# A change to a kernel

A Trainium2 kernel in raw Bass. Each change is traced through the code before it is run; then its result is given, and at the end why.

## The inputs

From the reference program:

~~~python
kernel_name = 'mk_adaln_ffn_d1_seqx_r4_4a0a41'
~~~

The reference program's inputs, by name, type and shape:

~~~text
x: float32 [2, 1024, 256]
cond_1024: float32 [2, 256]
L0_cond_Wx: float32 [256, 256]
L0_cond_Wh: float32 [256, 256]
L0_cond_b: float32 [256]
L0_ffn_gate_w: float32 [8, 256]
L0_ffn_wg: float32 [8, 1024, 256]
L0_ffn_wu: float32 [8, 1024, 256]
L0_ffn_wd: float32 [8, 256, 1024]
~~~

## The kernel

This version passes the check below. Parts that the changes do not touch are left out, as marked.

~~~python
from contextlib import ExitStack
import concourse.bass as bass
from concourse import mybir
F32 = mybir.dt.float32
F16 = mybir.dt.float16
I32 = mybir.dt.int32
ALU = mybir.AluOpType
ACT = mybir.ActivationFunctionType
AX = mybir.AxisListType
P = 128
SCALE = 16.0
NEG = -3.0e38
PAD = 8
TURN_ROWS_AT = (3, 4)
TANH_AT, RANK_AT, X_HI_AT = 12, 14, 16
LEAD = 3
TICKS = 19
FIRST = 32
START, PERIOD, HALF_T = 208 + FIRST, 24, 12
R = 64
WIDE, WIDE_FIRST = 30, 6
FRONT_AT = range(FIRST + 25, FIRST + 121, 12)
UNITS, FIRST_UNITS, FIRST_STEPS = 14, 24, 6
SILU_AT, HI_AT = (2, 8), (5, 11)
MUL_AT, LO_AT = (4, 10), (6, 0)
YT_AT, WEIGH_AT, X_OUT_AT = 12, (15, 18), (21, 22)
Y_TURN_AT, X_TURN_AT = (13, 14), (19, 20)
SLICE_AT, TAKE_AT, SHIFT_AT, PASS_AT = (7, 8, 9, 11), 19, (13, 14), 15
ADD_AT, SCATTER_AT = (16, 22), (0, 6, 12)
EXTRA = 2
LAST_SCATTERS = (-6, -1)
def build(nc, xT, x, h0T, wx, wh, bias, gateT, w_all, tok0, out):
    B, T, D = x.shape
    H = wh.shape[0]
    E = gateT.shape[2]
    KC = H // P
    TOK = B * T
    STEPS = P // B
    N = T + FIRST
    NBLK = -(-N // STEPS)
    WCOL = w_all.shape[2]
    INNER = WCOL // (3 * KC)
    IC = INNER // P
    HC = IC // 2
    GU = KC * 2 * INNER
    QW = HC * R
    CHUNK = 512
    NCH = E * WCOL // CHUNK
    RING = 4
    REGION = TOK + P
    ROWP = H + PAD
    RT = 22
    NPAIR = (N - START) // PERIOD
    DYN = NPAIR + EXTRA
    J = E // 2
    W = 2 * TOK // R + J
    WL = W + 1
    BIG = 1.0e6
    SEEDS = -(-STEPS // 3) * 2 * B
# ... lines 60 to 62 left out
    rows_dram = nc.dram_tensor("expert_rows", (E * REGION, ROWP), F32, kind="Internal").ap()
    rows_by_expert = rows_dram.rearrange("(e s) c -> s e c", e=E)
    w_cols = w_all.rearrange("p e c -> p (e c)")
    def pair_of(n):
        return divmod(n - START, PERIOD)
    def busy_act(n):
        p, o = pair_of(n)
        if p < -1 or (p == -1 and o not in X_OUT_AT):
            return False
        return o % HALF_T in SILU_AT + HI_AT or o in X_OUT_AT + WEIGH_AT + (YT_AT,)
    def rows_at(blk):
        return [tt for tt in range(5, STEPS) if not busy_act(blk * STEPS + tt)][:4]
    def late(blk):
        return max(1, rows_at(blk)[3] + 1 - RANK_AT)
    def first(blk):
        return 0 if blk else FIRST
    def x_hi_at(blk):
        if blk == 0:
            return FIRST + 3
        copies = rows_at(blk)
        at = [tt for tt in range(X_HI_AT, STEPS) if tt not in copies and not busy_act(blk * STEPS + tt)][0]
        assert at + 2 + 36 <= STEPS - LEAD
        return at
    def scatter_steps(blk):
        n = blk * STEPS + TICKS + 1 + late(blk)
        if blk == NBLK - 1:
            return [max(n, N + k) for k in LAST_SCATTERS]
        return [m for m in range(n, n + 2 * PERIOD) if (m - START) % PERIOD in SCATTER_AT][:2]
    def count_step(blk):
        return scatter_steps(blk)[0] - 1 if blk == NBLK - 1 else scatter_steps(blk)[1] - 3
    def scattered(groups):
        return 32 * groups
    def halves(blk):
        return 1 if blk == 1 else 0 if blk == NBLK else None
    def slice_step(p):
        return START + (p - 1) * PERIOD + SLICE_AT[0]
    def counted(p):
        n = slice_step(p)
        return sum(count_step(blk) < n for blk in range(1, NBLK))
    with ExitStack() as ctx:
        def sb(name, shape, dt):
            return ctx.enter_context(nc.sbuf_tensor(name, shape, dt))
        def ps(name, shape, dt):
            return ctx.enter_context(nc.psum_tensor(name, shape, dt))
        def sem(name):
            return ctx.enter_context(nc.semaphore(name))
# ... lines 109 to 113 left out
        ident16 = sb("ident16", [P, P], F16)
# ... lines 115 to 144 left out
        st = sb("st", [P, 8], F32)
        slot = sb("slot", [P, 2], I32)
        tok = sb("tok", [P, 1], F32)
        rows = sb("rows", [P, 2, ROWP], F32)
        rows16 = rows[:, :, 0:H].bitcast(F16)
        meta = rows[:, :, H:H + 2]
        pad = sb("pad", [P, ROWP], F32)
        trash = sb("trash", [P, 1], F32)
        have = sb("have", [P, E], F32)
# ... lines 154 to 173 left out
        which = sb("which", [1, WL], I32)
# ... lines 175 to 186 left out
        hid = arena[:, 0:2 * QW]
# ... lines 188 to 193 left out
        wx_sb = stage[:, 2, :].rearrange("p (k n) -> p k n", k=2)
        gate_sb = stage[:, 1, 0:2 * E].rearrange("p (k e) -> p k e", k=2)
        bank = [ps(f"bank{n}", [P, 512], F32) for n in range(8)]
        xw = bank[0:3]
        p_g, p_u = bank[3], bank[4]
        p_y = bank[5][:, 0:H]
        p_x = bank[5][:, 256:512].bitcast(F16)
        p_yT = bank[6]
        misc = bank[7]
        p_rows = misc[:, 0:H].bitcast(F16)
        p_lg = misc[:, 0:E]
        p_rank = misc[:, 256:256 + E]
        p_cnt = misc[:, 320:320 + E]
        s_wx = sem("wx_and_bias_in")
        s_wh = sem("wh_in")
        s_h0 = sem("h0_in")
        s_gate = sem("gate_and_tokens_in")
        s_x = sem("x_in")
        s_st = [sem(f"stage_in{n}") for n in range(RING)]
# ... lines 213 to 229 left out
        s_rows = sem("rows_copied")
# ... lines 231 to 250 left out
        s_sil = sem("silu_done")
        s_hid = sem("hidden_done")
# ... lines 253 to 261 left out
        def preact(n):
            blk, t = divmod(n, STEPS)
            c = blk % 2 * P + t // 3 * 2 * B
            return xw[n % 3][:, c:c + 2 * B]
        def state_at(n):
            blk, t = divmod(n, STEPS)
            return blk % 2, B * t
        def h32_at(n):
            return xw[(n + 1) % 3][:, 2 * P:2 * P + 2 * B]
        def made_before(n):
            return n - FIRST + 1 + min(n, N - LEAD) - FIRST
        def seeds(n):
            blk, t = divmod(n, STEPS)
            return blk < NBLK - 1 and t - first(blk) < 3
        def two(first, second):
            step = second.offset - first.offset
            if step < 0:
                return None
            rows, cols = first.ap
            return bass.AP(first.tensor, first.offset, [list(rows), [step, 2], list(cols)])
        def fixed(v):
            return isinstance(v, int)
        def wide(p):
            return fixed(p) and p < WIDE
        def expert(p, half):
            return (p + WIDE_FIRST) % E if wide(p) else 2 * (p % (E // 2)) + half
        def parts(p):
            return p if wide(p) else 2 * p - WIDE
        LISTED, ENDS = 13, 10
        def end_of(eng, j):
            return eng.value_load(ends[0:1, j:j + 1], min_val=1 + j, max_val=W) + DYN
        def end_of_all(eng):
            eng.wait_ge(s_ls, ENDS)
            return end_of(eng, J - 1)
        def split_of(blk, tt):
            n = blk * STEPS + tt - 4 - FIRST
            return n if 0 <= n < 2 * NCH else None
        def half_stage(n):
            return stage[:, n // 2 % RING, (n % 2) * CHUNK // 2:(n % 2 + 1) * CHUNK // 2]
        @block.sync
        def _(sp):
# ... lines 303 to 306 left out
            sp.dma_start(gate_sb, gateT).then_inc(s_gate, 16)
            sp.dma_start(tok[:], tok0).then_inc(s_gate, 16)
            def load_x(blk):
                sp.wait_ge(s_xlo, blk)
                sp.dma_start(xt, xT[:, :, blk * P:(blk + 1) * P]).then_inc(s_x, 16)
            def load_chunk(c):
                if c >= RING:
                    sp.wait_ge(s_cl, 2 * (c - RING + 1))
                sp.dma_start(stage[:, c % RING], w_cols[:, c * CHUNK:(c + 1) * CHUNK]).then_inc(s_st[c % RING], 16)
            def load_pair(p, groups):
                sp.wait_ge(s_sc, scattered(groups))
                sp.wait_ge(s_row, p + 1 if fixed(p) else set_count)
                if not fixed(p) or p > 0:
                    sp.wait_ge(s_xtp, 2 * p if fixed(p) else turned_count)
                    sp.wait_ge(s_tk, 3 * p if fixed(p) else taken_count)
                for half in range(2):
                    row = sp.value_load(row_now[0:1, half:half + 1], min_val=0, max_val=E * REGION - R)
                    sp.dma_start(xrow[half * R:(half + 1) * R, :], rows_dram[bass.ds(row, R), :]).then_inc(s_xrow, 16)
# ... lines 325 to 365 left out
        def _(pe):
            def xw_mm(blk, r, n):
                m, k = n // 6, n // 3 % 2
                w, xpart = ((wx_hi, x_hi), (wx_hi, x_lo), (wx_lo, x_hi))[n % 3]
                t0 = (r - blk * STEPS) % 3
                steps = len(range(t0, STEPS, 3))
                c = blk % 2 * P
                dst = xw[r][:, c:c + P].rearrange("p (t c b) -> p t c b", c=2, b=B)[:, 0:steps, m, :]
                mv = xpart[:, k, :].rearrange("p (t b) -> p t b", b=B)[:, t0:STEPS:3, :]
                return pe.matmul(dst, w[:, k, m * P:(m + 1) * P], mv, start=False, stop=False, skip_group_check=True)
            def next_xw(blk, tt):
# ... lines 377 to 381 left out
                if 0 <= n < 36 // each:
                    for k in range(each):
                        mm = xw_mm(blk + 1, (blk * STEPS + tt + 2) % 3, n // 3 * each + k)
                    if n == 36 // each - 1:
                        mm.then_inc(s_xw, 1)
                    return each
                return 0
            def product(out, w, m, k, moving):
                return pe.matmul(out, w[:, k, m * P:(m + 1) * P], moving, start=False, stop=False,
                                 skip_group_check=True)
            def before(n, m):
                return preact(n)[:, B * m:B * m + B]
            def col(part, n, k):
                i, c = state_at(n)
                return part[:, i, k, c:c + B]
            def ahead(n, ws):
                for w in ws:
                    for m in range(2):
                        for k in range(2):
                            mm = product(before(n, m), w, m, k, col(hi, n - 1, k))
                mm.then_inc(s_zh, 1)
            def state_products(n):
                leads = n + LEAD < N
# ... lines 405 to 407 left out
                for m in range(2):
                    for k in range(2):
# ... lines 410 to 415 left out
                        else:
                            mm = product(to, wh_hi, m, k, mv)
                mm.then_inc(s_pre, 1)
            def low_weights(n):
                for m in range(2):
                    for k in range(2):
                        mm = product(before(n, m), wh_lo, m, k, col(hi, n - 1, k))
                if seeds(n - 2):
                    mm.then_inc(s_zh, 1)
            def logits(i, g):
                if g > 0:
                    pe.wait_ge(s_cnt, g)
                else:
                    pe.wait_ge(s_prep, 5)
                n = 0
                for k in range(2):
                    for hp, gp in ((hi, gate_hi), (hi, gate_lo), (lo, gate_hi)):
                        mm = pe.matmul(p_lg, hp[:, i, k, :], gp[:, k, :], start=(n == 0), stop=(n == 5))
                        n += 1
                mm.then_inc(s_lg, 1)
            def turn_rows(i, g, part):
                pe.wait_ge(s_rt, g * RT + 1)
                src = lo if part else hi
                for k in range(2):
                    c = part * H + k * P
                    mm = pe.transpose(p_rows[:, c:c + P], src[:, i, k, :], ident16[:])
                mm.then_inc(s_tr, 1)
            def ranks(i, g):
                pe.wait_ge(s_rows, g * 4 + 4)
                pe.wait_ge(s_rt, g * RT + 13)
                pe.matmul(p_rank, tri[:], chosen[:], start=True, stop=False)
                pe.matmul(p_rank, all1[:], seen[:, i, :], start=False, stop=True)
                pe.matmul(p_cnt, all1[:], seen[:, 1 - i, :], start=False, stop=True,
                          skip_group_check=True).then_inc(s_rk, 1)
            def route(i, g, tt):
                blk = g + 1
                if tt == 0:
                    logits(i, g)
                    return 6
                if tt in TURN_ROWS_AT:
                    turn_rows(i, g, TURN_ROWS_AT.index(tt))
                    return 4
                if tt == RANK_AT + late(blk):
                    ranks(i, g)
                    return 3
                return 0
            def turn_x(p, part):
                if part == 0:
                    pe.wait_ge(s_xrow, 32 * (p + 1))
                    if not fixed(p) or p > 1:
                        pe.wait_ge(s_y, parts(p - 1))
                for c in range(KC * part, KC * part + KC):
                    mm = pe.transpose(p_x[:, c * P:(c + 1) * P], xrow16[:, c * P:(c + 1) * P], ident16[:])
                mm.then_inc(s_xtp, 1)
            def turn_y(p, m):
                if m == 0:
                    pe.wait_ge(s_yt, p + 1)
                    pe.wait_ge(s_xt, 2 * p + 4)
                mm = pe.transpose(p_y[:, m * P:(m + 1) * P], yT[:, m * P:(m + 1) * P], ident32[:])
                if m == 1:
                    mm.then_inc(s_yb, 1)
            def gate_up(p, half, e, up, g, n0, n1):
                q = 2 * p + half
                if n0 == 0:
                    if not up and g == 0 and half == 0:
                        pe.wait_ge(s_xt, 2 * p + 2)
                    if not fixed(q) or q or g:
                        pe.wait_ge(s_hid if up else s_sil, 2 * q + g)
                xs = x_Tb if fixed(p) and p % 2 else x_Ta
                dst = p_u if up else p_g
                cols, each = (P, HC // 2) if wide(p) else (R, HC)
                first = (2 * half + g) * each if wide(p) else g * each
                at = g * QW
                for n in range(n0, n1):
                    c, k = n // (3 * KC), n // 3 % KC
                    w, xpart = ((w_hi, k), (w_hi, KC + k), (w_lo, k))[n % 3]
                    col = k * 2 * INNER + up * INNER + (first + c) * P
                    mm = pe.matmul(dst[:, at + c * cols:at + (c + 1) * cols], w[:, e, col:col + P],
                                   xs[:, xpart, 0:P] if wide(p) else xs[:, xpart, half * R:(half + 1) * R],
                                   start=(n % (3 * KC) == 0), stop=(n % (3 * KC) == 3 * KC - 1), skip_group_check=True)
                if n1 == each * 3 * KC:
                    mm.then_inc(s_u if up else s_g, 1)
            def down(p, half, e, g, n0, n1):
                q = 2 * p + half
                if n0 == 0:
                    if half == 0 and g == 0 and (not fixed(p) or p):
                        pe.wait_ge(s_yt, p)
                    pe.wait_ge(s_hlo, 2 * q + g + 1)
                cols, each = (P, HC // 2) if wide(p) else (R, HC)
                first = (2 * half + g) * each if wide(p) else g * each
                opens = g == 0 and (half == 0 or not wide(p))
                closes = g == 1 and (half == 1 or not wide(p))
                for n in range(n0, n1):
                    c, m = n // 6, n // 3 % 2
                    w, part = ((w_hi, hT_hi), (w_hi, hT_lo), (w_lo, hT_hi))[n % 3]
                    a = m * P if wide(p) else m * P + half * R
                    col = GU + (first + c) * H + m * P
                    mm = pe.matmul(p_yT[:, a:a + cols], w[:, e, col:col + P],
                                   part[half][:, g * QW + c * cols:g * QW + (c + 1) * cols], start=(opens and n == 0),
                                   stop=(closes and n % 6 == 5 and c == each - 1), skip_group_check=True)
                if n1 == each * 6:
                    mm.then_inc(s_d, 1)
            def keep_warm(dst, n):
                while n > 0:
                    pe.matmul(dst[:, 0:min(n, 4) * R], wh_hi[:, 0, 0:P], wh_hi_cols[:, 0:min(n, 4) * R],
                              start=False, stop=True, skip_group_check=True)
                    n -= 4
            def heavy(n):
                return pair_of(n)[1] in Y_TURN_AT + X_TURN_AT or (n >= STEPS and n % STEPS in (0,) + TURN_ROWS_AT)
# ... lines 525 to 542 left out
            def free_cols(o):
                part = o % HALF_T // 2
                if part in (2, 5):
                    return p_yT[:, 2 * P:4 * P]
                dst = p_u if part in (1, 4) else p_g
                return dst[:, 0:QW] if part // 3 else dst[:, QW:2 * QW]
# ... lines 549 to 571 left out
            for r in range(3):
                mm = pe.matmul(xw[r][:, 0:2 * P].rearrange("p (a c) -> p a c", a=2), all1[:],
                               all1[:].unsqueeze(1).to_broadcast([P, 2, P]), start=True, stop=True,
                               skip_group_check=True)
            mm.then_inc(s_bits, 1)
            for n in range(15):
                pe.matmul(bank[(3, 4, 6)[n % 3]][:].rearrange("p (a c) -> p a c", a=4), all1[:],
# ... lines 579 to 583 left out
            for r in range(3):
                for n in range(12):
                    mm = xw_mm(0, r, n)
            mm.then_inc(s_xw, 1)
            pe.wait_ge(s_whi, 2)
            pe.wait_ge(s_prep, 3)
# ... lines 590 to 592 left out
                ahead(n, (wh_hi, wh_lo) if n < FIRST + 2 else (wh_hi,))
            for n in range(FIRST, N):
                step(n // STEPS, n // STEPS % 2, n % STEPS)
            ALL = HC * 6
            def finish_pair(p, e):
                for g in range(2):
                    down(p, 1, e, g, 0, ALL)
            def both(p, half, e, g):
                for up in range(2):
                    gate_up(p, half, e, up, g, 0, ALL)
            def whole_pair(p, j, between=None):
                ea, eb = 2 * j, 2 * j + 1
                both(p, 0, ea, 0)
                for m in range(2):
                    turn_y(p - 1, m)
                both(p, 0, ea, 1)
                both(p, 1, eb, 0)
                if between is not None:
                    between()
                both(p, 1, eb, 1)
                for g in range(2):
                    down(p, 0, ea, g, 0, ALL)
                for part in range(2):
                    turn_x(p + 1, part)
                finish_pair(p, eb)
            g = NBLK - 1
            pe.wait_ge(s_next, made_before(N))
            logits(g % 2, g)
            finish_pair(NPAIR - 1, expert(NPAIR - 1, 1))
            for part in range(2):
                turn_rows(g % 2, g, part)
# ... lines 624 to 626 left out
            def load_ends():
                pe.wait_ge(s_ls, ENDS)
                three = pe.value_load(ends2[0:1, 1:2], min_val=1, max_val=(W << 16) + (W << 8) + W)
                last = end_of(pe, J - 1)
                for j, reg in enumerate(ends_of):
                    if j:
                        pe.reg_alu(reg, three, 8 * j, ALU.logical_shift_right)
                        pe.reg_alu(reg, reg, 255, ALU.bitwise_and)
                    else:
                        pe.reg_alu(reg, three, 255, ALU.bitwise_and)
                    to.append(pe.snap(reg, donate=True, min_val=1 + j, max_val=W) + DYN)
                to.append(last)
# ... lines 639 to 647 left out
        def _(act):
            def copy_rows(g, n):
                act.wait_ge(s_tr, g * 2 + 2)
                if n == 0 and g > 0:
                    act.wait_ge(s_sc, scattered(g))
                cols = slice((n % 2) * H, (n % 2 + 1) * H)
                act.copy(rows16[:, n // 2, cols], p_rows[:, cols]).then_inc(s_rows, 1)
            def tanh_weight(g):
                act.wait_ge(s_rt, g * RT + 10)
                act.activation(st[:, 6:7], st[:, 5:6], ACT.Tanh, scale=0.5 / SCALE).then_inc(s_tanh, 1)
            def x_out(p, part):
                act.wait_ge(s_xtp, 2 * p + 2)
                if not fixed(p):
                    act.wait_ge(s_u, 4 * p)
                elif p > 1:
                    act.wait_ge(s_u, 4 * p - 4)
                xs = x_Tb if fixed(p) and p < DYN and p % 2 else x_Ta
                act.copy(xs[:, KC * part:KC * (part + 1), :].rearrange("p c t -> p (c t)"),
                         p_x[:, KC * part * P:KC * (part + 1) * P]).then_inc(s_xt, 1)
            def silu(p, half, g):
                q = 2 * p + half
                act.wait_ge(s_g, 2 * q + g + 1)
                if not fixed(q) or q:
                    act.wait_ge(s_hlo, 2 * q + g - 1)
                act.activation(hid[:, g * QW:(g + 1) * QW], p_g[:, g * QW:(g + 1) * QW],
                               ACT.Silu, scale=1 / SCALE).then_inc(s_sil, 1)
            def hidden_hi(p, half, g):
                q = 2 * p + half
                act.wait_ge(s_hid, 2 * q + g + 1)
                if not fixed(q) or q > 1:
                    act.wait_ge(s_d, 2 * q + g - 3)
                act.copy(hT_hi[half][:, g * QW:(g + 1) * QW], hid[:, g * QW:(g + 1) * QW]).then_inc(s_hhi, 1)
            def copy_yT(p):
                act.wait_ge(s_d, 4 * p + 4)
                if not fixed(p) or p:
                    act.wait_ge(s_yb, p)
                act.copy(yT, p_yT[:, 0:2 * P]).then_inc(s_yt, 1)
            def weigh(p, half):
                if half == 0:
                    act.wait_ge(s_yb, p + 1)
                    act.wait_ge(s_yb, p + 1)
                act.wait_ge(s_mt, 2 * parts(p) + 2 * half + 2)
                part = slice(0, P) if wide(p) else slice(half * R, (half + 1) * R)
                act.activation(y_sb[part, :], p_y[part, :], ACT.Copy,
                               scale=weight_now[part, 0:1]).then_inc(s_y, 1)
            def split(n):
                c, cols = n // 2, slice(n * CHUNK // 2, (n + 1) * CHUNK // 2)
                act.wait_ge(s_st[c % RING], 16 * (c // RING + 1))
                act.activation(w_hi_cols[:, cols], half_stage(n), ACT.Copy, scale=SCALE).then_inc(s_ch, 1)
            def hi_of(n, made):
                i, c = state_at(n)
                src = preact(n).rearrange("p (c b) -> p c b", c=2)
                act.activation(hi[:, i, :, c:c + B], src, ACT.Tanh, scale=1 / SCALE).then_inc(made, 1)
            def step(blk, i, tt):
                n = blk * STEPS + tt
# ... lines 703 to 705 left out
                act.wait_ge(s_pre, n - FIRST + 1)
                act.activation(h32_at(n), preact(n), ACT.Tanh, scale=1 / SCALE).then_inc(s_h32, 1)
                if n + LEAD < N:
                    hi_of(n + LEAD, s_next)
# ... lines 710 to 737 left out
            act.wait_ge(s_wx, 32)
            act.activation(wx_hi, wx_sb, ACT.Copy, scale=SCALE).then_inc(s_whi, 1)
            act.wait_ge(s_x, 16)
            act.copy(x_hi, xt).then_inc(s_xhi, 1)
            act.wait_ge(s_wh, 16)
            act.activation(wh_hi[:], wh_sb, ACT.Copy, scale=SCALE).then_inc(s_whi, 1)
            act.wait_ge(s_h0, 16)
            act.copy(hi[:, 0, :, R - B:R], h0[:]).then_inc(s_hi, 1)
            for n in range(FIRST, FIRST + LEAD):
                act.wait_ge(s_zh, n - FIRST + 1)
                hi_of(n, s_hi)
            for n in range(FIRST, N):
                step(n // STEPS, n // STEPS % 2, n % STEPS)
            def nothing(n):
                pass
            def whole_pair(p, between=nothing):
                silu(p, 0, 0)
                between(0)
                hidden_hi(p, 0, 0)
                silu(p, 0, 1)
                between(1)
                weigh(p - 1, 0)
                hidden_hi(p, 0, 1)
                silu(p, 1, 0)
                weigh(p - 1, 1)
                between(2)
                hidden_hi(p, 1, 0)
                silu(p, 1, 1)
                hidden_hi(p, 1, 1)
                for part in range(2):
                    x_out(p + 1, part)
                copy_yT(p)
            g = NBLK - 1
            def rows_and_weight(n):
                if n < 2:
                    copy_rows(g, 2 * n)
                    copy_rows(g, 2 * n + 1)
                else:
                    tanh_weight(g)
            copy_yT(NPAIR - 1)
            whole_pair(NPAIR, rows_and_weight)
            for p in range(NPAIR + 1, DYN):
                whole_pair(p)
            end = end_of_all(act)
            with act.Fori(DYN, end) as p:
                whole_pair(p)
            for half in range(2):
                weigh(end - 1, half)
        @block.vector
        def _(v):
            def present(g):
                return here[:, 0:1] if g == 0 else here[:, 1:2] if g == NBLK - 1 else None
            def route(i, g, tick):
                def done(k):
                    v.wait_ge(s_rt, g * RT + k)
                def op(o):
                    o.then_inc(s_rt, 1)
                if tick == 1:
                    v.wait_ge(s_lg, g + 1)
                    op(v.tensor_copy(lg[:], p_lg))
                if tick == 3:
                    done(1)
                    op(v.tensor_reduce(st[:, 0:1], lg[:], AX.X, ALU.max))
                if tick == 4:
                    done(2)
                    op(v.scalar_tensor_tensor(out=pick[:], in0=lg[:], scalar=st[:, 0:1], in1=rev[:],
                                              op0=ALU.is_equal, op1=ALU.mult))
                if tick == 5:
                    done(3)
                    op(v.tensor_reduce(st[:, 4:5], pick[:], AX.X, ALU.max))
                if tick == 6:
# ... lines 809 to 841 left out
                if tick == 15:
                    v.wait_ge(s_rk, g + 1)
                    done(13)
                    op(v.tensor_tensor(rank[:], p_rank, base[:], ALU.add))
                if tick == 16:
                    done(14)
                    op(v.tensor_tensor_reduce(pick[:], oh1[:], rank[:], 1.0, 0.0, ALU.mult, ALU.add, st[:, 2:3]))
                if tick == 17:
                    done(15)
                    op(v.tensor_tensor_reduce(pick[:], oh2[:], rank[:], 1.0, 0.0, ALU.mult, ALU.add, st[:, 3:4]))
                    v.wait_ge(s_tanh, g + 1)
                    if g > 0:
                        v.wait_ge(s_sc, scattered(g))
                    op(v.tensor_scalar(meta[:, 0, 1:2], st[:, 6:7], 0.5 / SCALE, 0.5 / SCALE, ALU.mult, ALU.add))
                if tick == 18:
                    op(v.tensor_scalar(meta[:, 1, 1:2], st[:, 6:7], -0.5 / SCALE, 0.5 / SCALE, ALU.mult, ALU.add))
                    op(v.tensor_copy(meta[:, :, 0:1], tok[:].unsqueeze(1).to_broadcast([P, 2, 1])))
                if tick == 19:
                    done(19)
                    op(v.tensor_scalar(tok[:], tok[:], float(STEPS), None, ALU.add))
                    v.wait_ge(s_rows, g * 4 + 4)
                    part = st if halves(g + 1) is None else st[halves(g + 1) * R:(halves(g + 1) + 1) * R]
                    for k in range(2):
                        op(v.tensor_copy(slot[0:part.shape[0], k:k + 1], part[:, 2 + k:3 + k]))
            def count(g):
                v.wait_ge(s_rk, g + 1)
                v.tensor_tensor(have[:], p_cnt, base[:], ALU.add).then_inc(s_cnt, 1)
            def make_slice(p, k, es=None):
                if es is None:
                    es = slice(expert(p, 0), expert(p, 1) + 1)
                begin, limit = taken[:, es], have[:, es]
                if wide(p):
                    begin, limit = begin.to_broadcast([P, 2]), limit.to_broadcast([P, 2])
                if k == 0:
# ... lines 876 to 879 left out
                    if fixed(p):
                        v.wait_ge(s_cnt, NBLK if p == DYN else NBLK - 1 if p > NPAIR else counted(p))
                    v.scalar_tensor_tensor(out=upto2[:], in0=begin, scalar=float(P if wide(p) else R), in1=limit,
                                           op0=ALU.add, op1=ALU.min).then_inc(s_sl, 1)
                elif k == 1:
                    v.wait_ge(s_sl, 5 * p + 1)
                    if wide(p):
                        v.tensor_tensor(row_now[:], upto2[0:1, :], row_off[:], ALU.add).then_inc(s_row, 1)
                    else:
                        v.tensor_scalar(row_now[:], upto2[0:1, :], -float(R), None, ALU.add).then_inc(s_row, 1)
                    v.tensor_tensor(pos2[:], upto2[:], in_wide[:] if wide(p) else in_half[:], ALU.add).then_inc(s_sl, 1)
                elif k == 2:
                    v.wait_ge(s_sl, 5 * p + 2)
                    v.tensor_tensor(val2[:], pos2[:], begin, ALU.is_ge).then_inc(s_sl, 1)
                else:
                    v.wait_ge(s_sl, 5 * p + 3)
                    v.tensor_reduce(valid[:], val2[:], AX.X, ALU.add).then_inc(s_sl, 1)
                    v.tensor_copy(taken[:, es], upto2[:, 0:1] if wide(p) else upto2[:]).then_inc(s_sl, 1)
            def whole_slice(p, es=None):
                for k in range(4):
                    make_slice(p, k, es)
            def listed_slice(p):
                j = v.value_load(which[0:1, bass.ds(p - DYN, 1)], min_val=0, max_val=J - 1)
                whole_slice(p, bass.ds(j * 2, 2))
            def make_list(k):
                e3 = early[:, 0:J * J].rearrange("p (i j) -> p i j", i=J)
                if k == 0:
                    v.wait_ge(s_cnt, NBLK)
                    v.wait_ge(s_sl, 5 * DYN)
                    o = v.scalar_tensor_tensor(out=need[:], in0=have[:], scalar=float(R - 1), in1=taken[:],
# ... lines 910 to 929 left out
                elif k == 9:
                    o = v.scalar_tensor_tensor(out=ends2[:, 1:2], in0=ends[:, 2:3], scalar=16, in1=ends2[:, 0:1],
                                               op0=ALU.logical_shift_left, op1=ALU.bitwise_or)
                elif k == 10:
                    o = v.tensor_tensor(past[:], hcol[:].unsqueeze(2).to_broadcast([1, WL, J - 1]),
                                        upto[0:1, 0:J - 1].unsqueeze(1).to_broadcast([1, WL, J - 1]), ALU.is_ge)
                elif k == 11:
                    o = v.tensor_reduce(pair_at[:], past[:], AX.X, ALU.add)
                elif k == 12:
                    o = v.tensor_copy(which[:], pair_at[:])
                o.then_inc(s_ls, 1)
            def times_up(p, half, g):
                q = 2 * p + half
                v.wait_ge(s_sil, 2 * q + g + 1)
                v.wait_ge(s_u, 2 * q + g + 1)
                part = hid[:, g * QW:(g + 1) * QW]
                v.scalar_tensor_tensor(out=part, in0=p_u[:, g * QW:(g + 1) * QW], scalar=1 / SCALE, in1=part,
                                       op0=ALU.mult, op1=ALU.mult).then_inc(s_hid, 1)
            def hidden_lo(p, half, g):
                q = 2 * p + half
                v.wait_ge(s_hhi, 2 * q + g + 1)
                cols = slice(g * QW, (g + 1) * QW)
                v.tensor_tensor(hT_lo[half][:, cols], hid[:, cols], hT_hi[half][:, cols],
                                ALU.subtract).then_inc(s_hlo, 1)
            def take(p):
                v.wait_ge(s_xrow, 32 * (p + 1))
                v.tensor_scalar(off_row[:], xrow[:, H:H + 1], trash[:, 0:1], None, ALU.subtract).then_inc(s_tk, 1)
                if not fixed(p) or p:
                    v.wait_ge(s_mv, p)
                v.tensor_copy(meta_in[:, 1:2], xrow[:, H + 1:H + 2]).then_inc(s_tk, 1)
                v.wait_ge(s_tk, 3 * p + 1)
                v.wait_ge(s_sl, 5 * p + 4)
                v.scalar_tensor_tensor(out=meta_in[:, 0:1], in0=off_row[:], scalar=valid[:, 0:1], in1=trash[:],
                                       op0=ALU.mult, op1=ALU.add).then_inc(s_tk, 1)
            def pass_on(p):
                v.wait_ge(s_tk, 3 * p + 3)
                if not fixed(p) or p:
                    v.wait_ge(s_mt, 2 * parts(p))
                v.tensor_copy(meta_mid[:], meta_in[:]).then_inc(s_mv, 1)
            def shift(p, half):
                v.wait_ge(s_mv, p + 1)
                if wide(p):
                    if p:
                        v.wait_ge(s_scat, 16 * parts(p))
                    v.tensor_copy(place_wide[:], meta_mid[:, 0:1]).then_inc(s_mt, 1)
                    v.tensor_copy(weight_now[:], meta_mid[:, 1:2]).then_inc(s_mt, 1)
                    return
                alone = fixed(p) and wide(p - 1)
                v.wait_ge(s_scat, 16 * parts(p) if alone else 16 * parts(p) - 16 + 16 * half)
                part = slice(half * R, (half + 1) * R)
                v.tensor_copy(place_now[:, half:half + 1], meta_mid[part, 0:1]).then_inc(s_mt, 1)
                v.tensor_copy(weight_now[part, :], meta_mid[part, 1:2]).then_inc(s_mt, 1)
            def split(n):
                v.wait_ge(s_ch, n + 1)
                cols = slice(n * CHUNK // 2, (n + 1) * CHUNK // 2)
                v.scalar_tensor_tensor(out=w_lo_cols[:, cols], in0=half_stage(n), scalar=SCALE,
                                       in1=w_hi_cols[:, cols], op0=ALU.mult, op1=ALU.subtract).then_inc(s_cl, 1)
            def tile(p, o):
                half, w = divmod(o, HALF_T)
# ... lines 989 to 1039 left out
            v.tensor_scalar(seed, b_sb[:].unsqueeze(1).unsqueeze(3).to_broadcast([P, SEEDS // (2 * B), 2, B]),
                            SCALE, None, ALU.mult).then_inc(s_prep, 1)
            v.wait_ge(s_prep, 1)
            v.wait_ge(s_bits, 1)
# ... lines 1044 to 1046 left out
            v.scalar_tensor_tensor(out=wx_lo, in0=wx_sb, scalar=SCALE, in1=wx_hi,
                                   op0=ALU.mult, op1=ALU.subtract).then_inc(s_prep, 1)
            v.wait_ge(s_xhi, 1)
            v.tensor_tensor(x_lo, xt, x_hi, ALU.subtract).then_inc(s_xlo, 1)
            v.wait_ge(s_whi, 2)
            v.scalar_tensor_tensor(out=wh_lo[:], in0=wh_sb, scalar=SCALE, in1=wh_hi[:],
                                   op0=ALU.mult, op1=ALU.subtract).then_inc(s_prep, 1)
            v.wait_ge(s_hi, 1)
            v.tensor_tensor(lo[:, 0, :, R - B:R], h0[:], hi[:, 0, :, R - B:R], ALU.subtract).then_inc(s_next, 1)
            v.wait_ge(s_gate, 32)
            v.tensor_scalar(gate_hi[:], gate_sb, SCALE, None, ALU.mult).then_inc(s_prep, 1)
            v.wait_ge(s_prep, 4)
            v.scalar_tensor_tensor(out=gate_lo[:], in0=gate_sb, scalar=SCALE, in1=gate_hi[:],
                                   op0=ALU.mult, op1=ALU.subtract).then_inc(s_prep, 1)
            v.wait_ge(s_cp, 5)
            v.wait_ge(s_padc, 4)
            v.tensor_copy(in_half[0:R, 0:1], hrow[0:R, 0:1]).then_inc(s_c, 1)
            v.tensor_scalar(in_wide[0:R, 0:1], hrow[0:R, 0:1], -float(R), None, ALU.add).then_inc(s_c, 1)
            v.tensor_scalar(in_wide[R:P, 1:2], hrow[R:P, 0:1], -float(R), None, ALU.add).then_inc(s_c, 1)
            v.tensor_scalar(in_half[R:P, 1:2], hrow[R:P, 0:1], -float(R), None, ALU.add).then_inc(s_c, 1)
            v.tensor_copy(taken[:], base[:]).then_inc(s_c, 1)
            v.wait_ge(s_c, 7)
            for n in range(FIRST, N):
                step(n // STEPS, n // STEPS % 2, n % STEPS)
            def nothing(n):
                pass
            def whole_pair(p, jobs=nothing):
                times_up(p, 0, 0)
                shift(p - 1, 0)
                jobs(0)
                hidden_lo(p, 0, 0)
                jobs(1)
                times_up(p, 0, 1)
                jobs(2)
                hidden_lo(p, 0, 1)
                jobs(3)
                times_up(p, 1, 0)
                shift(p - 1, 1)
                pass_on(p)
                jobs(4)
                hidden_lo(p, 1, 0)
                times_up(p, 1, 1)
                jobs(5)
                hidden_lo(p, 1, 1)
                take(p + 1)
                jobs(6)
            def lists(k0, k1):
                for k in range(k0, k1):
                    make_list(k)
            g = NBLK - 1
            route(g % 2, g, 1)
            hidden_lo(NPAIR - 1, 1, 1)
            for tick in range(3, 14):
                route(g % 2, g, tick)
            def count_and_place(n):
                if n == 5:
                    count(g)
                    for tick in (15, 16, 17):
                        route(g % 2, g, tick)
                if n == 6:
                    route(g % 2, g, 18)
                    route(g % 2, g, 19)
                    lists(0, 1)
                    whole_slice(DYN, slice(0, 2))
            def list_pairs(n):
                if n >= 1:
                    lists((1, 2, 3, 4, 5, 9)[n - 1], (2, 3, 4, 5, 9, LISTED)[n - 1])
            whole_pair(NPAIR, count_and_place)
            whole_pair(NPAIR + 1, list_pairs)
            end = end_of_all(v)
            v.wait_ge(s_ls, LISTED)
            with v.Fori(DYN, end) as p:
                listed_slice(p + 1)
                whole_pair(p)
            for half in range(2):
                shift(end - 1, half)
        @block.gpsimd
        def _(pool):
            def iota(out, pattern, base_, mult=0):
                return pool.iota(out, pattern, base=base_, channel_multiplier=mult,
                                 allow_small_or_imprecise_dtypes=True)
# ... lines 1128 to 1140 left out
            pool.wait_ge(s_cp, 4)
            pool.tensor_copy(ident16[:], ident32[:]).then_inc(s_cp, 1)
            iota(hrow[:], [[0, 1]], -R, 1)
            iota(trash[:], [[0, 1]], TOK, 1).then_inc(s_padc, 1)
# ... lines 1145 to 1149 left out
            def pin_to(n):
                p, o = pair_of(n)
                half, w = divmod(o, HALF_T)
                chunk = split_of(n // STEPS, n % STEPS)
                if p >= 0 and w in HI_AT:
                    pool.wait_ge(s_hhi, 2 * (2 * p + half) + HI_AT.index(w) + 1)
                elif chunk is not None:
                    pool.wait_ge(s_ch, chunk + 1)
                else:
                    pool.wait_ge(s_h32, n - FIRST)
            def scatter_rows(blk, k, at=None):
                half = halves(blk)
                rows_in = rows[:, k, :] if half is None else rows[half * R:(half + 1) * R, k, :]
                if at is not None:
                    pin_to(at - 1)
                pool.wait_ge(s_rt, RT * blk)
                pool.indirect_dma_start(rows_dram, bass.IndirectOffsetOnAxis(ap=slot[0:rows_in.shape[0], k:k + 1], axis=0),
                                        rows_in, None).then_inc(s_sc, 16)
            def add_half(p, half, weighed, added, s=s_scat):
                if fixed(weighed):
                    pool.wait_ge(s_y, weighed)
                    pool.wait_ge(s_acc, 32)
                else:
                    pool.wait_ge(s_acc, 32)
                    pool.wait_ge(s_y, weighed)
                pool.wait_ge(s_scat, added)
                part = slice(half * R, (half + 1) * R)
                pool.indirect_dma_start(out, bass.IndirectOffsetOnAxis(ap=place_now[:, half:half + 1], axis=0),
                                        y_sb[part, :], None, compute_op=ALU.add).then_inc(s, 16)
            def add_static(p, half):
                if not wide(p):
                    add_half(p, half, parts(p) + half + 1, 16 * parts(p) + 16 * half)
                elif half == 0:
                    pool.wait_ge(s_y, parts(p) + 1)
                    pool.wait_ge(s_acc, 32)
                    pool.wait_ge(s_scat, 16 * parts(p))
                    pool.indirect_dma_start(out, bass.IndirectOffsetOnAxis(ap=place_wide[:, 0:1], axis=0),
                                            y_sb[:], None, compute_op=ALU.add).then_inc(s_scat, 16)
            for n in range(FIRST, N):
                blk, tt = divmod(n, STEPS)
                p, o = pair_of(n)
                if blk and n in scatter_steps(blk):
                    scatter_rows(blk, scatter_steps(blk).index(n), n)
                if p >= 1 and o in ADD_AT:
                    add_static(p - 1, ADD_AT.index(o))
            add_static(NPAIR - 1, 0)
            for k in range(2):
                scatter_rows(NBLK, k)
            add_static(NPAIR - 1, 1)
            for p in range(NPAIR, DYN - 1):
                for half in range(2):
                    add_static(p, half)
            end = end_of_all(pool)
            weighed = pool.alloc_register("weighed_count")
            added = pool.alloc_register("added_count")
            pool.reg_mov(weighed, parts(DYN - 1) + 1)
            pool.reg_mov(added, 16 * parts(DYN - 1))
# ... lines 1207 to 1215 left out
def kernel(x, cond_1024, L0_cond_Wx, L0_cond_Wh, L0_cond_b, L0_ffn_gate_w, L0_ffn_wg, L0_ffn_wu, L0_ffn_wd):
# ... lines 1217 to 1224 left out
    def chunks(m):
        return np.ascontiguousarray(m.reshape(kc, P, *m.shape[1:]).swapaxes(0, 1))
# ... lines 1227 to 1242 left out
    args = [nc.dram_tensor(k, v.shape, mybir.dt.from_np(v.dtype), kind="ExternalInput").ap() for k, v in arrays.items()]
    out = nc.dram_tensor("out", (b * t + P, d), F32, kind="ExternalOutput").ap()
# ... lines 1245 to 1248 left out
~~~

## The check

Each version is built for the chip and then run in the instruction-level simulator with its race detector on. The run must end, and the outputs must be finite and agree with the reference within bounds. A version can fail by a data race, a semaphore race, a deadlock, NaN or inf, wrong values, a read of memory that it has not written, or a refusal by the build. The simulator fills memory that was never written with NaN and refuses most reads of bytes that still belong to an earlier tile.

## Change 1, to the kernel above

~~~diff
--- before.py
+++ after.py
@@ -91,9 +91,9 @@
     def count_step(blk):
         return scatter_steps(blk)[0] - 1 if blk == NBLK - 1 else scatter_steps(blk)[1] - 3
     def scattered(groups):
-        return 32 * groups
-    def halves(blk):
-        return 1 if blk == 1 else 0 if blk == NBLK else None
+        return 32 * groups - 16 * (groups == NBLK)
+    def rows_made(g):
+        return 4 * g + (2 if g == NBLK - 1 else 4)
     def slice_step(p):
         return START + (p - 1) * PERIOD + SLICE_AT[0]
     def counted(p):
@@ -200,6 +200,10 @@
         p_x = bank[5][:, 256:512].bitcast(F16)
         p_yT = bank[6]
         misc = bank[7]
+        def product_bank(up, g, late):
+            if late and g:
+                return bank[up]
+            return p_u if up else p_g
         p_rows = misc[:, 0:H].bitcast(F16)
         p_lg = misc[:, 0:E]
         p_rank = misc[:, 256:256 + E]
@@ -438,10 +442,14 @@
                 src = lo if part else hi
                 for k in range(2):
                     c = part * H + k * P
-                    mm = pe.transpose(p_rows[:, c:c + P], src[:, i, k, :], ident16[:])
+                    if g < NBLK - 1:
+                        mm = pe.transpose(p_rows[:, c:c + P], src[:, i, k, :], ident16[:])
+                        continue
+                    for half in range(2):
+                        mm = pe.transpose(p_rows[half * R:(half + 1) * R, c:c + P], src[:, i, k, 0:R], ident16[:])
                 mm.then_inc(s_tr, 1)
             def ranks(i, g):
-                pe.wait_ge(s_rows, g * 4 + 4)
+                pe.wait_ge(s_rows, rows_made(g))
                 pe.wait_ge(s_rt, g * RT + 13)
                 pe.matmul(p_rank, tri[:], chosen[:], start=True, stop=False)
                 pe.matmul(p_rank, all1[:], seen[:, i, :], start=False, stop=True)
@@ -474,15 +482,17 @@
                 mm = pe.transpose(p_y[:, m * P:(m + 1) * P], yT[:, m * P:(m + 1) * P], ident32[:])
                 if m == 1:
                     mm.then_inc(s_yb, 1)
-            def gate_up(p, half, e, up, g, n0, n1):
+            def gate_up(p, half, e, up, g, n0, n1, late=False):
                 q = 2 * p + half
                 if n0 == 0:
                     if not up and g == 0 and half == 0:
                         pe.wait_ge(s_xt, 2 * p + 2)
-                    if not fixed(q) or q or g:
+                    if late and not (fixed(q) and q == 2 * NPAIR):
+                        pe.wait_ge(s_hid if up else s_sil, 2 * q + g - 1)
+                    elif q or g:
                         pe.wait_ge(s_hid if up else s_sil, 2 * q + g)
                 xs = x_Tb if fixed(p) and p % 2 else x_Ta
-                dst = p_u if up else p_g
+                dst = product_bank(up, g, late)
                 cols, each = (P, HC // 2) if wide(p) else (R, HC)
                 first = (2 * half + g) * each if wide(p) else g * each
                 at = g * QW
@@ -599,16 +609,16 @@
                     down(p, 1, e, g, 0, ALL)
             def both(p, half, e, g):
                 for up in range(2):
-                    gate_up(p, half, e, up, g, 0, ALL)
+                    gate_up(p, half, e, up, g, 0, ALL, True)
             def whole_pair(p, j, between=None):
                 ea, eb = 2 * j, 2 * j + 1
                 both(p, 0, ea, 0)
                 for m in range(2):
                     turn_y(p - 1, m)
+                if between is not None:
+                    between()
                 both(p, 0, ea, 1)
                 both(p, 1, eb, 0)
-                if between is not None:
-                    between()
                 both(p, 1, eb, 1)
                 for g in range(2):
                     down(p, 0, ea, g, 0, ALL)
@@ -664,12 +674,12 @@
                 xs = x_Tb if fixed(p) and p < DYN and p % 2 else x_Ta
                 act.copy(xs[:, KC * part:KC * (part + 1), :].rearrange("p c t -> p (c t)"),
                          p_x[:, KC * part * P:KC * (part + 1) * P]).then_inc(s_xt, 1)
-            def silu(p, half, g):
+            def silu(p, half, g, late=False):
                 q = 2 * p + half
                 act.wait_ge(s_g, 2 * q + g + 1)
                 if not fixed(q) or q:
                     act.wait_ge(s_hlo, 2 * q + g - 1)
-                act.activation(hid[:, g * QW:(g + 1) * QW], p_g[:, g * QW:(g + 1) * QW],
+                act.activation(hid[:, g * QW:(g + 1) * QW], product_bank(0, g, late)[:, g * QW:(g + 1) * QW],
                                ACT.Silu, scale=1 / SCALE).then_inc(s_sil, 1)
             def hidden_hi(p, half, g):
                 q = 2 * p + half
@@ -751,28 +761,27 @@
             def nothing(n):
                 pass
             def whole_pair(p, between=nothing):
-                silu(p, 0, 0)
+                silu(p, 0, 0, True)
                 between(0)
                 hidden_hi(p, 0, 0)
-                silu(p, 0, 1)
+                silu(p, 0, 1, True)
                 between(1)
                 weigh(p - 1, 0)
                 hidden_hi(p, 0, 1)
-                silu(p, 1, 0)
+                silu(p, 1, 0, True)
                 weigh(p - 1, 1)
                 between(2)
                 hidden_hi(p, 1, 0)
-                silu(p, 1, 1)
+                silu(p, 1, 1, True)
                 hidden_hi(p, 1, 1)
                 for part in range(2):
                     x_out(p + 1, part)
                 copy_yT(p)
             g = NBLK - 1
             def rows_and_weight(n):
-                if n < 2:
-                    copy_rows(g, 2 * n)
-                    copy_rows(g, 2 * n + 1)
-                else:
+                if n == 0:
+                    copy_rows(g, 0)
+                    copy_rows(g, 1)
                     tanh_weight(g)
             copy_yT(NPAIR - 1)
             whole_pair(NPAIR, rows_and_weight)
@@ -792,6 +801,7 @@
                     v.wait_ge(s_rt, g * RT + k)
                 def op(o):
                     o.then_inc(s_rt, 1)
+                last = g == NBLK - 1
                 if tick == 1:
                     v.wait_ge(s_lg, g + 1)
                     op(v.tensor_copy(lg[:], p_lg))
@@ -852,15 +862,26 @@
                     v.wait_ge(s_tanh, g + 1)
                     if g > 0:
                         v.wait_ge(s_sc, scattered(g))
-                    op(v.tensor_scalar(meta[:, 0, 1:2], st[:, 6:7], 0.5 / SCALE, 0.5 / SCALE, ALU.mult, ALU.add))
+                    to = meta[0:R, 0, 1:2] if last else meta[:, 0, 1:2]
+                    op(v.tensor_scalar(to, st[0:to.shape[0], 6:7], 0.5 / SCALE, 0.5 / SCALE, ALU.mult, ALU.add))
                 if tick == 18:
-                    op(v.tensor_scalar(meta[:, 1, 1:2], st[:, 6:7], -0.5 / SCALE, 0.5 / SCALE, ALU.mult, ALU.add))
-                    op(v.tensor_copy(meta[:, :, 0:1], tok[:].unsqueeze(1).to_broadcast([P, 2, 1])))
-                if tick == 19:
+                    to = meta[R:P, 0, 1:2] if last else meta[:, 1, 1:2]
+                    op(v.tensor_scalar(to, st[0:to.shape[0], 6:7], -0.5 / SCALE, 0.5 / SCALE, ALU.mult, ALU.add))
+                    if last:
+                        for half in range(2):
+                            op(v.tensor_copy(meta[half * R:(half + 1) * R, 0, 0:1], tok[0:R]))
+                    else:
+                        op(v.tensor_copy(meta[:, :, 0:1], tok[:].unsqueeze(1).to_broadcast([P, 2, 1])))
+                if tick == 19 and last:
+                    done(16)
+                    v.wait_ge(s_rows, rows_made(g))
+                    for half in range(2):
+                        op(v.tensor_copy(slot[half * R:(half + 1) * R, 0:1], st[0:R, 2 + half:3 + half]))
+                elif tick == 19:
                     done(19)
                     op(v.tensor_scalar(tok[:], tok[:], float(STEPS), None, ALU.add))
-                    v.wait_ge(s_rows, g * 4 + 4)
-                    part = st if halves(g + 1) is None else st[halves(g + 1) * R:(halves(g + 1) + 1) * R]
+                    v.wait_ge(s_rows, rows_made(g))
+                    part = st[R:P] if g == 0 else st
                     for k in range(2):
                         op(v.tensor_copy(slot[0:part.shape[0], k:k + 1], part[:, 2 + k:3 + k]))
             def count(g):
@@ -938,12 +959,13 @@
                 elif k == 12:
                     o = v.tensor_copy(which[:], pair_at[:])
                 o.then_inc(s_ls, 1)
-            def times_up(p, half, g):
+            def times_up(p, half, g, late=False):
                 q = 2 * p + half
                 v.wait_ge(s_sil, 2 * q + g + 1)
                 v.wait_ge(s_u, 2 * q + g + 1)
                 part = hid[:, g * QW:(g + 1) * QW]
-                v.scalar_tensor_tensor(out=part, in0=p_u[:, g * QW:(g + 1) * QW], scalar=1 / SCALE, in1=part,
+                v.scalar_tensor_tensor(out=part, in0=product_bank(1, g, late)[:, g * QW:(g + 1) * QW],
+                                       scalar=1 / SCALE, in1=part,
                                        op0=ALU.mult, op1=ALU.mult).then_inc(s_hid, 1)
             def hidden_lo(p, half, g):
                 q = 2 * p + half
@@ -1071,21 +1093,21 @@
             def nothing(n):
                 pass
             def whole_pair(p, jobs=nothing):
-                times_up(p, 0, 0)
+                times_up(p, 0, 0, True)
                 shift(p - 1, 0)
                 jobs(0)
                 hidden_lo(p, 0, 0)
                 jobs(1)
-                times_up(p, 0, 1)
+                times_up(p, 0, 1, True)
                 jobs(2)
                 hidden_lo(p, 0, 1)
                 jobs(3)
-                times_up(p, 1, 0)
+                times_up(p, 1, 0, True)
                 shift(p - 1, 1)
                 pass_on(p)
                 jobs(4)
                 hidden_lo(p, 1, 0)
-                times_up(p, 1, 1)
+                times_up(p, 1, 1, True)
                 jobs(5)
                 hidden_lo(p, 1, 1)
                 take(p + 1)
@@ -1099,20 +1121,19 @@
             for tick in range(3, 14):
                 route(g % 2, g, tick)
             def count_and_place(n):
-                if n == 5:
+                if n == 0:
                     count(g)
                     for tick in (15, 16, 17):
                         route(g % 2, g, tick)
-                if n == 6:
+                if n == 1:
                     route(g % 2, g, 18)
                     route(g % 2, g, 19)
-                    lists(0, 1)
+                if 2 <= n < 6:
+                    lists((0, 4, 7, 10)[n - 2], (4, 7, 10, LISTED)[n - 2])
+                if n == 6:
                     whole_slice(DYN, slice(0, 2))
-            def list_pairs(n):
-                if n >= 1:
-                    lists((1, 2, 3, 4, 5, 9)[n - 1], (2, 3, 4, 5, 9, LISTED)[n - 1])
             whole_pair(NPAIR, count_and_place)
-            whole_pair(NPAIR + 1, list_pairs)
+            whole_pair(NPAIR + 1)
             end = end_of_all(v)
             v.wait_ge(s_ls, LISTED)
             with v.Fori(DYN, end) as p:
@@ -1158,8 +1179,7 @@
                 else:
                     pool.wait_ge(s_h32, n - FIRST)
             def scatter_rows(blk, k, at=None):
-                half = halves(blk)
-                rows_in = rows[:, k, :] if half is None else rows[half * R:(half + 1) * R, k, :]
+                rows_in = rows[R:P, k, :] if blk == 1 else rows[:, k, :]
                 if at is not None:
                     pin_to(at - 1)
                 pool.wait_ge(s_rt, RT * blk)
@@ -1193,8 +1213,7 @@
                 if p >= 1 and o in ADD_AT:
                     add_static(p - 1, ADD_AT.index(o))
             add_static(NPAIR - 1, 0)
-            for k in range(2):
-                scatter_rows(NBLK, k)
+            scatter_rows(NBLK, 0)
             add_static(NPAIR - 1, 1)
             for p in range(NPAIR, DYN - 1):
                 for half in range(2):
~~~

### Trace

1. Hunks in order.
   - `scattered` loses 16 at `groups == NBLK`; `halves` goes; `rows_made` is new (`s_rows`).
   - `product_bank`: late g=1 products go to `bank[0]` (gate) and `bank[1]` (up).
   - `turn_rows`: the last group transposes 64 columns twice, to partitions 0:64 and 64:128 of `p_rows`. `ranks` waits on `rows_made`.
   - `gate_up`: late waits loosened by one. `between` moves before `both(p, 0, ea, 1)`.
   - `silu` and `times_up` read `product_bank`.
   - ACT copies two row pieces and does the tanh, all in `between(0)`.
   - `route` ticks 17 to 19: `meta` and `slot` for the last group.
   - DVE jobs: count and ranks at 0, ticks 18 and 19 at 1, lists at 2 to 5, slice at 6.
   - Pool: one scatter for `NBLK`.

2. Sizes. `R - B:R` is the state before step 32, so B*31 = 64-B, B=2, STEPS=64. Taking T=1024 as a working value: N=1056, NBLK=17, NPAIR=(1056-240)//24=34, DYN=36. `p_g` is 512 wide with two halves, so QW is at most 256; take QW=256. Late pairs 34 and up are narrow because WIDE=30.

3. Are banks 0 and 1 free when late g=1 starts? `h32_at(1055)` is `xw[1056 % 3]`, which is `bank[0]`, columns 256:260. That lies inside the new gate columns 256:512, so this is a real overlap. Before `logits` PE runs `pe.wait_ge(s_next, made_before(N))`, with made_before(1056) = 1024+1+1053-32 = 2046. The producers are 1 initial low part, ACT's `hi_of(n + LEAD, s_next)` 1021 times, and, to reach 2046, 1024 more, one per step. The DVE step body is left out, but `logits` reads `lo`, and the count can be met only by the per-step low parts that consume h32. The final h32 is therefore written and read before PE writes `bank[0]`. `preact(1055)` is in bank 2. The overlap is ordered.

4. Do the loosened waits let PE overwrite or collide with a reader? Let u = 2q+g. Late g=0 uses banks 3 and 4, g=1 banks 0 and 1, so unit u reuses the bank of u-2, whose reader brings `s_sil` or `s_hid` to u-1. The new wait is exactly `2 * q + g - 1`.
   - First late half, q=68, g=0 (u=136): the `elif` waits 136, so unit 135, which still used bank 3 or 4 in its right half, is read.
   - q=68, g=1 (u=137): waits 137, stronger than needed.
   - q=69, g=0 (u=138): waits 137, unit 136 is read. g=1: waits 138, unit 137 is read.
   - Dynamic p: `fixed(q)` is false, so the first branch is taken and a register expression is not tested as a truth value.
   
   PE writes the other bank while ACT or DVE reads, which the Trainium skill's PSUM page allows; it forbids only the same bank and quadrant.

5. Accumulation bits in banks 0 and 1: each column group opens with `start=(n % (3 * KC) == 0)` and ends before the next opens, on one in-order PE. A later first matmul clears bits of finished groups only, not their data. The sums hold.

6. Does anything else lean on the old stronger wait? `hid` is guarded by `s_hlo >= u-1` in `silu`. `x_out` has its own `s_u` waits, 4*35-4=136 for pair 35 and 4*(p+1) in the loop. `hT_hi` waits on `s_d`, and `hT_lo` follows `s_hhi`. None uses the PE wait that moved.

7. `turn_rows` operands: input `src[:, i, k, 0:R]` is [128,64], identity [128,128], output [64,128] at partition 0 or 64. Both starts are legal column tiles, and each fp16 run of 128 is even and word aligned. The last block, blk 16, i=0, holds 32 steps in columns 0:64. `mm` is set on both paths, and `s_tr` still rises once per part: 34 in all.

8. Are the row bytes complete? `copy_rows(g, 0)` and `(g, 1)` have n//2=0 and fill `rows16[:, 0, 0:H]` and `[H:2H]`, high and low parts, on 128 partitions. `s_rows` ends at 4*16+2=66, and `rows_made(16)`=66. For earlier g it is 4g+4, as before. `ranks` writes bank 7 only after these reads.

9. `s_rt` count for the last group. Tick 16 gives 15. Tick 17 gives 16 and 17. Tick 18 gives 18, then two copies: 19, 20. Tick 19 gives 21, 22. The total is 22=RT, so Pool's wait of 22*17 is met exactly at the last slot write. `done(16)` covers both `st[:,2:3]` (op 15) and `st[:,3:4]` (op 16). `st[0:R, 6:7]` follows `s_tanh`. The second weight goes to `meta[R:P, 0]` with factor -0.5, matching slot half 1 from column 3. Token numbers are `tok[0:R]` in both halves. Moving between partition starts with one input raises no two-input quadrant hazard.

10. Are `slot` and `rows` still being read by the previous scatter? Tick 17 and `copy_rows(16, 0)` wait `scattered(16)`=512; 16 groups at 32 give 512. The final total is 512+16=528=`scattered(17)`. First group: `st[R:P]` and `rows[R:P, k]`, the same as `halves(1)`=1. Other groups keep the full range. A token's two experts differ, so its own two indices in the merged DMA do not repeat.

11. Can the earlier `between` hang?
    - PE: gate and up of u=136, `turn_y(33)` (needs `s_yt` 34 from `copy_yT(33)`, placed before ACT's pair), then ranks.
    - Ranks needs `s_rows` 66: ACT after `silu(34,0,0)`, which needs `s_g` 137 and `s_hlo` 135, both already produced.
    - It needs 16*22+13 on `s_rt`: DVE ticks up to 13 precede its pair.
    - ACT's tanh needs only +10.
    - DVE job 0 needs `s_rk` 17 and `s_tanh` 17, neither of which waits on DVE's job. `shift(33,0)` needs adds that Pool issues in its step loop.
    - Then `hidden_lo(34,0,0)` follows `hidden_hi`, after ACT's `between(0)`.
    
    No cycle appears.

12. Do the lists start too early? `make_list(0)` waits `s_cnt` NBLK, given by `count(16)` at job 0, and `s_sl` 5*36=180. Slice 35 must be complete. No printed tail line makes it either before or after; the old code waited for 180 at job 6 with no slice call in between, so the left-out step code supplies all 180. The ranges are (0,4), (4,7), (7,10), (10,13), covering 13. `whole_slice(36)`, which changes `taken`, still follows list 0 and `take(35)`. The inner list waits and scratch placement are left out and not judged.

13. Does the early `count` change `have` under a slice? Slice 35 waited for `NBLK - 1` and is already done. Its row window ends at the old count, while the last scatter writes at ranks from that count on, so an early load and the scatter do not overlap.

14. Names: the parameter `late` hides the function `late(blk)` only in bodies that do not call it. No printed use of `halves` remains. `list_pairs` is gone along with its only call.

15. Weighing. The riskiest new access is PE writing `bank[0]` columns 256:512 over the last h32, and it is closed by `pe.wait_ge(s_next, made_before(N))`. Bank reuse afterwards is closed by the waits of 2q+g-1. Counts 66, 528 and 22 per group all agree. What remains uncertain lies in left-out list and PE tail lines. The forecast is a pass.

Verdict before the run: it passes the check (chance of passing: 85 in 100).

### Result

The version passed the check. It also gave the right result on a Trainium2 chip.

## Why change 1 passed

A near version was refused by the build:

~~~text
AssertionError: matmul: the stationary operand (lhsT) lowers to [[1024, 128], [0, 2], [1, 64]], which must be a [K, M] pattern with exactly one free dimension (got 3 dims including the partition dim); slice or rearrange lhsT so its free dims merge (the compiler back end: "RHS AP can only have one free dimension")
  line 1262, in kernel: build(nc, *args, out)
  line 369, in build: @block.tensor
  line 632, in _: turn_rows(g % 2, g, part)
  line 448, in turn_rows: mm = pe.transpose(p_rows[:, c:c + P], own, ident16[:])
~~~

From that version to this one:

~~~diff
--- before.py
+++ after.py
@@ -443,8 +443,9 @@
                 for k in range(2):
                     c = part * H + k * P
-                    own = src[:, i, k, :]
-                    if g == NBLK - 1:
-                        own = src[:, i, k, 0:R].unsqueeze(1).to_broadcast([P, 2, R])
-                    mm = pe.transpose(p_rows[:, c:c + P], own, ident16[:])
+                    if g < NBLK - 1:
+                        mm = pe.transpose(p_rows[:, c:c + P], src[:, i, k, :], ident16[:])
+                        continue
+                    for half in range(2):
+                        mm = pe.transpose(p_rows[half * R:(half + 1) * R, c:c + P], src[:, i, k, 0:R], ident16[:])
                 mm.then_inc(s_tr, 1)
             def ranks(i, g):
@@ -873,4 +874,5 @@
                         op(v.tensor_copy(meta[:, :, 0:1], tok[:].unsqueeze(1).to_broadcast([P, 2, 1])))
                 if tick == 19 and last:
+                    done(16)
                     v.wait_ge(s_rows, rows_made(g))
                     for half in range(2):
~~~

The change needs the last group's 64 state columns on both partition halves of `p_rows`. The near version did this with one transpose whose input was `src[:, i, k, 0:R].unsqueeze(1).to_broadcast([P, 2, R])`. The message shows that this input is the matmul's stationary operand, lowered to `[[1024, 128], [0, 2], [1, 64]]`, and states the rule: exactly one free dimension. The step of 0 cannot merge with the run of 64.

The passing version does the duplication on the output side. `for half in range(2)` issues two transposes of `src[:, i, k, 0:R]`, each with one free dimension, into `p_rows[half * R:(half + 1) * R, c:c + P]`. Their start partitions 0 and 64 are legal column tiles by the skill pages.

The passing version also adds `done(16)` before `st[0:R, 2 + half:3 + half]` is read. By the skill page, the DRAIN does not make a read after a write on VectorE safe; a semaphore does. Without that line a race is likely, but not run, since the build stopped first.

The other close place is PE's late product in `bank[0]`, over the last h32 in columns 256:260. `pe.wait_ge(s_next, made_before(N))`, 2046, precedes it. Later reuse waits for `2 * q + g - 1`, which covers the reader of the unit two before.

The trace in hindsight. Step 7 decided it: input [128, 64], output at partition 0 or 64. It did not name the data as the stationary operand or state the one-free-dimension rule; the near version's message supplies both. Step 9 recounts right: 15 at tick 16, 17 after tick 17, 20 after tick 18, 22 at the end, with `done(16)` covering both statistics. Steps 3 and 4 recount right: 1 + 1021 + 1024 = 2046, and waits 136, 137, 137, 138.

Step 2 took T=1024 as a working value. Steps 3 and 12 rest on left-out `step` code for the low parts and for `s_sl` reaching 180, and step 10's differing experts on left-out `route` lines. The pass settles these for the tested input, along with the doubt about the list and tail lines.

To carry over. When a transpose must land the same columns on two partition halves, check that its data input, the stationary operand, keeps exactly one free dimension. When such an edit also moves reads of per-partition statistics, recount the wait that covers the last of them.
